# A change to a kernel

A Trainium2 kernel in raw Bass for eight cores. Each change is traced through the code before it is run; then its result is given, and at the end why.

## The inputs

From the reference program:

~~~python
kernel_name = 'mk_seq_postln_d1_jaxref_r4_c762b7'
~~~

The reference program's inputs, by name, type and shape, before any split over the cores:

~~~text
L0_attn_x: float32 [2, 2048, 256]
L0_attn_ln1_g: float32 [256]
L0_attn_ln1_b: float32 [256]
L0_attn_Wq: float32 [256, 1024]
L0_attn_Wk: float32 [256, 1024]
L0_attn_Wv: float32 [256, 1024]
L0_attn_Wo: float32 [1024, 256]
L0_attn_ln2_g: float32 [256]
L0_attn_ln2_b: float32 [256]
L0_attn_Wf1: float32 [256, 1024]
L0_attn_Wf2: float32 [1024, 256]
L0_ffn_q_w: float32 [256, 256]
L0_ffn_q_b: float32 [256]
L0_ffn_k_w: float32 [256, 128]
L0_ffn_k_b: float32 [128]
L0_ffn_v_w: float32 [256, 128]
L0_ffn_v_b: float32 [128]
L0_ffn_o_w: float32 [256, 256]
L0_ffn_o_b: float32 [256]
L0_ffn_router_w: float32 [256, 8]
L0_ffn_router_b: float32 [8]
L0_ffn_w1: float32 [8, 256, 512]
L0_ffn_b1: float32 [8, 512]
L0_ffn_w2: float32 [8, 512, 256]
L0_ffn_b2: float32 [8, 256]
~~~

## The kernel

This version passes the check below. Parts that the changes do not touch are left out, as marked.

~~~python
from contextlib import ExitStack
import concourse.bass as bass
from concourse import mybir
F32 = mybir.dt.float32
BF16 = mybir.dt.bfloat16
U32 = mybir.dt.uint32
F32R = mybir.dt.float32r
ACT = mybir.ActivationFunctionType
ALU = mybir.AluOpType
AX = mybir.AxisListType
P = 128
B, T, D = 2, 2048, 256
ST = 512
NT = ST // P
STEPS = T // ST
CORES = B * STEPS
DC = D // P
H = 16
DH = 64
PAIRS = H // 2
DF = 1024
FC = DF // P
LAT = D // 2
KPH = LAT // H
VW = KPH + 1
PARTS = 2
E = 8
EF = 2 * D
EC = EF // P
EPS_LN = 1e-5
EPS_DEN = 1e-6
def identity_matrix(eng, tile, done):
    eng.memset(tile, 0.0).then_inc(done, 1)
    eng.wait_ge(done, 1)
    eng.affine_select(out=tile, in_=tile, compare_op=ALU.not_equal, fill=1.0, base=0,
                      pattern=[[-1, P]], channel_multiplier=1).then_inc(done, 1)
class Steps:
    def __init__(self, sem):
        self.sem, self.n = sem, 0
    def mark(self, instruction):
        self.n += 1
        instruction.then_inc(self.sem, 1)
def linear_attention_stage(nc, a, scratch, x3_own):
    ctx = ExitStack()
    with ctx:
        def sb(name, shape, dt=F32):
            return ctx.enter_context(nc.sbuf_tensor(name, shape, dt))
        def bank(name):
            return ctx.enter_context(nc.psum_tensor(name, [P, 512], F32))
        def sem(name):
            return ctx.enter_context(nc.semaphore(name))
# ... lines 52 to 98 left out
        A = [bank("acc0"), bank("acc1")]
        TR = bank("turn")
        KQ = [bank("kq0"), bank("kq1")]
        Z = A + KQ
        QUERY_BANKS = Z + Z
        def query_bank(g, n):
            return NUM[n] if g == 0 and n < 2 else QUERY_BANKS[n]
        HIDDEN_BANKS = Z
        V2 = KQ[1]
        num_den = ctx.enter_context(nc.psum_tensor("num_den", [P, 1024], F32))
        NUM = [num_den[:, 512 * o:512 * o + 512] for o in range(2)]
        U = bank("upd")
        TURNED = [[TR, TR], [TR, NUM[1]], [TR, TR], NUM]
# ... lines 112 to 143 left out
        U_USES = 3 * NT
        FFN = [bank[:, 0:D] for bank in (NUM[0], NUM[1], U, TR)]
        SMALL = 16 * 8
        K_EARLY = 5
        block = ctx.enter_context(nc.Block())
        def by_chunk(t):
            return t.rearrange("(c p) n -> p c n", p=P)
        def staged(i):
            return kT[:, 4 * i:4 * i + 4, :].rearrange("p (c o) s -> p c (o s)", c=DC)
        xs = a["L0_attn_x"].rearrange("(n p) d -> p n d", p=P)
        @block.sync
        def _(sp):
# ... lines 156 to 165 left out
            def store_values(g):
                sp.wait_ge(v2_taken, g + 1)
                sp.dma_start(scratch["v"][:, g * NT:(g + 1) * NT, :], vst[:, :, :]).then_inc(v_stored, 16)
            sp.wait_ge(ones_made, 1)
            minus_ones = hidden_parts[:, :, :, :].rearrange("p a b s -> p (a b s)").bitcast(F32)
            sp.dma_start(scratch["k"][:, STACKED, :, :], minus_ones).then_inc(ones_stored, 16)
            sp.dma_start(scratch["q"][:, STACKED, :, :], minus_ones[:, 0:ST]).then_inc(ones_stored, 16)
            for g in range(STEPS + 1):
                if g < STEPS - 1:
                    store_values(g)
                sp.wait_ge(parts_ready, g + 1)
                for j in range(STACKED):
                    if g < STEPS:
                        sp.dma_start(scratch["k"][:, j, :, g * ST:(g + 1) * ST], parts[0][:, K_ROWS[j], :].bitcast(F32)).then_inc(parts_stored, 16)
                    else:
                        sp.dma_start(scratch["q"][:, j, :, :], parts[1][:, Q_ROWS[j], :].bitcast(F32)).then_inc(parts_stored, 16)
            store_values(STEPS - 1)
            sp.wait_ge(ones_stored, 16 * 2)
# ... lines 184 to 186 left out
        def _(pool):
# ... lines 188 to 190 left out
            pool.wait_ge(made, 2)
            pool.affine_select(out=ident[:, :], in_=ident[:, :], compare_op=ALU.not_equal, fill=1.0, base=0,
                               pattern=[[-1, P]], channel_multiplier=1).then_inc(made, 1)
            def root(k, g):
                pool.wait_ge(var_ready[k], g + 1)
                pool.tensor_tensor(rstd[:, :], var_eps[:, :], minus_half[:, :], ALU.pow).then_inc(rstd_ready[k], 1)
            def root1(k, tiles, done):
                pool.wait_ge(var_ready[k], done)
                pool.tensor_tensor(rstd1[:, tiles], var_eps1[:, tiles], minus_half[:, tiles], ALU.pow).then_inc(rstd_ready[k], 1)
            def load_x_norm(g):
                pool.wait_ge(norm_ready[0], g * NT)
                if g >= 3:
                    pool.wait_ge(proj_full, g - 2)
                    pool.wait_ge(v2_full, g - 2)
                pool.dma_start(x_norm[:, :, :], xs[:, g * NT:(g + 1) * NT, :]).then_inc(x_norm_ld, 16)
# ... lines 206 to 222 left out
            def load_x(g):
                pool.dma_start(x[:, :, :], xs[:, g * NT:(g + 1) * NT, :]).then_inc(x_ld, 16)
            def add_input(g):
                pool.wait_ge(norm_ready[1], g * NT + NT)
                pool.tensor_tensor(x1[:, :, :], x1[:, :, :], x[:, :, :], ALU.add).then_inc(skip_ready, 1)
                pool.wait_ge(skip_ready, g + 1)
# ... lines 229 to 244 left out
            pool.wait_ge(made, 4)
            pool.affine_select(out=causal[:, :], in_=causal[:, :], compare_op=ALU.is_ge, fill=0.0, base=0,
                               pattern=[[1, P]], channel_multiplier=-1).then_inc(made, 1)
            pool.wait_ge(made, 5)
# ... lines 249 to 252 left out
        W_ALL = 16 * 5
        @block.vector
        def _(v):
# ... lines 256 to 266 left out
            def split_feat(g, c):
                v.wait_ge(norm_taken[0], g * DC + c + 1)
                if g:
                    v.wait_ge(v_full, g * 2 * NT)
                own.mark(v.tensor_copy(feat_parts[:, 0, c, :], feat[:, c, :]))
                v.wait_ge(dve, own.n)
                v.tensor_tensor(feat_parts[:, 1, c, :], feat[:, c, :], feat_parts[:, 0, c, :], ALU.subtract).then_inc(feat_split, 1)
# ... lines 274 to 281 left out
            def normalise(k, g, src, dst):
                v.wait_ge(rstd_ready[k], g + 1)
                for t in range(NT):
                    v.tensor_scalar(dst[:, t, :], src(t), meanvar[:, t, 0:1], rstd[:, t:t + 1],
                                    ALU.subtract, ALU.mult).then_inc(norm_ready[k], 1)
# ... lines 287 to 296 left out
            def residual_statistics(g, tiles):
                statistics1(1, tiles, u_taken, lambda t: g * U_USES + (3 * t + 3 if t < NT - 1 else U_USES))
            def normalise1(k, tiles, done):
                v.wait_ge(rstd_ready[k], done)
                for t in tiles:
                    v.tensor_scalar(x3[:, t, :], y_tile(t), meanvar1[:, t, 0:1], rstd1[:, t:t + 1],
                                    ALU.subtract, ALU.mult).then_inc(norm_ready[k], 1)
            def phi_keys(g, n):
                v.wait_ge(k_exp, g * PAIRS + n + 1)
                v.scalar_tensor_tensor(kT[:, n, :], Z[n % 4][:, :], 0.0, ex[:, n % 2, :], ALU.max, ALU.add).then_inc(k_phi, 1)
            def phi_queries(g, n):
                v.wait_ge(q_exp, g * PAIRS + n + 1)
                v.scalar_tensor_tensor(qT[:, n, :], query_bank(g, n)[:, :], 0.0, ex[:, n % 2, :], ALU.max, ALU.add).then_inc(q_phi, 1)
            def mask(g, ch, q):
                v.wait_ge(kq_full, g * 16 + 4 * ch + q + 1)
                if g >= 2 and ch == 0 and q == 2:
                    v.wait_ge(v_stored, 16 * (g - 1))
                v.tensor_tensor(att[:, 8 * (q // 2) + q % 2:8 * (q // 2) + 8:2, :], KQ[q % 2][:, :].rearrange("p (h s) -> p h s", h=4),
                                causal[:, :].rearrange("p (o s) -> p o s", o=1).broadcast_to([P, 4, P]), ALU.mult).then_inc(masked, 1)
# ... lines 316 to 337 left out
            def residual(g, ch, use):
                v.wait_ge(u_full, g * U_USES + use + 1)
                if ch == 0:
                    v.wait_ge(x_ld, g * 16 + 16)
                v.tensor_tensor(x1[:, ch, :], U[:, 0:D], x[:, ch, :], ALU.add).then_inc(u_taken, 1)
            def next_values(g):
                v.wait_ge(v2_full, g + 1)
                if g:
                    v.wait_ge(v_stored, 16 * g)
                v.tensor_tensor(vst[:, :, :], V2[:, :].rearrange("p (t n) -> p t n", t=NT),
                                vb[:, :].rearrange("p (o n) -> p o n", o=1).broadcast_to([P, NT, LAT]), ALU.add).then_inc(v2_taken, 1)
            def split_first(g):
                v.wait_ge(proj_taken, g + 1)
                if 0 < g < STEPS:
                    v.wait_ge(parts_stored, 16 * STACKED * g)
                place = g // STEPS
                own.mark(v.tensor_copy(parts[place][:, 0, :], proj[:, place, :]))
            def split_others(g):
                place = g // STEPS
                v.wait_ge(dve, own.n)
                v.tensor_tensor(parts[place][:, 1, :], proj[:, place, :], parts[place][:, 0, :],
                                ALU.subtract).then_inc(parts_ready, 1)
            def keep_own(g):
                v.wait_ge(norm_ready[2], g * NT + NT)
                mine = own_step[:, g:g + 1]
                if g == 0:
                    v.tensor_scalar(x3_own[:, :, :], x3[:, :, :], mine, None, ALU.mult).then_inc(own_added, 1)
                else:
                    v.wait_ge(own_added, g)
                    v.scalar_tensor_tensor(x3_own[:, :, :], x3[:, :, :], mine, x3_own[:, :, :],
                                           ALU.mult, ALU.add).then_inc(own_added, 1)
            def split_feat2(g):
                for c in range(DC):
                    v.wait_ge(norm_taken[1], g * DC + c + 1)
                    own.mark(v.tensor_copy(feat2_parts[:, 0, c, :], feat2[:, c, :]))
                    v.wait_ge(dve, own.n)
                    v.tensor_tensor(feat2_parts[:, 1, c, :], feat2[:, c, :], feat2_parts[:, 0, c, :],
                                    ALU.subtract).then_inc(feat2_split, 1)
# ... lines 376 to 386 left out
            def x_tile(t):
                return x_norm[:, t, :]
            def y_tile(t):
                return y[:, t, :]
# ... lines 391 to 505 left out
        def _(s):
            for dst, name in ((ln1g, "L0_attn_ln1_g"), (ln1b, "L0_attn_ln1_b"), (ln2g, "L0_attn_ln2_g"), (ln2b, "L0_attn_ln2_b")):
                s.dma_start(dst[:, :], a[name].rearrange("(c p) -> p c", p=P),
                            allow_slow_non_contiguous=True).then_inc(small_ld, 16)
            s.dma_start(qb[:, :], a["L0_ffn_q_b"].rearrange("(h e d) -> h e d", h=H, e=2)[:, 0, :]
                        .rearrange("h (d o) -> h d o", o=1), allow_slow_non_contiguous=True).then_inc(small_ld, 16)
            s.dma_start(kb[:, :], a["L0_ffn_k_b"].rearrange("(p o) -> p o", o=1), allow_slow_non_contiguous=True).then_inc(small_ld, 16)
            s.dma_start(own_step[:, :], a["own_step"]).then_inc(small_ld, 16)
            s.dma_start(vb[:, :], a["L0_ffn_v_b"].rearrange("(o n) -> o n", o=1).broadcast_to([P, LAT])).then_inc(small_ld, 16)
            s.wait_ge(small_ld, SMALL)
            def take_turned(k, g, c, dst, gain=None, shift=None):
                s.wait_ge(norm_turned[k], g * DC + c + 1)
                if gain is None:
                    s.activation(dst[:, c, :], TURNED[k][c][:, :], ACT.Copy).then_inc(norm_taken[k], 1)
                else:
                    s.activation(dst[:, c, :], TURNED[k][c][:, :], ACT.Identity, bias=shift[:, c:c + 1], scale=gain[:, c:c + 1])\
                     .then_inc(norm_taken[k], 1)
            def exponential(full, done, g, n, use, bank):
                s.wait_ge(full, g * PAIRS + n + 1)
                s.activation(ex[:, n % 2, :], bank[:, :], ACT.Relu, scale=-1.0).then_inc(below_ready, 1)
                s.wait_ge(below_ready, use + 1)
                s.activation(ex[:, n % 2, :], ex[:, n % 2, :], ACT.Exp, scale=-1.0).then_inc(done, 1)
            def keys(g, ns):
                for n in ns:
                    if n >= 2:
                        s.wait_ge(k_phi, g * PAIRS + n - 1)
                    exponential(k_full, k_exp, g, n, g * 2 * PAIRS + n, Z[n % 4])
            def take_projection(g, bias):
                s.wait_ge(proj_full, g + 1)
                if 0 < g < STEPS:
                    s.wait_ge(parts_ready, g)
                s.activation(proj[:, g // STEPS, :], A[g // STEPS][:, :], ACT.Identity, bias=bias[:, :]).then_inc(proj_taken, 1)
            def take_values(g, ch, half):
                s.wait_ge(v_full, g * 8 + 2 * ch + half + 1)
                s.activation(vt[:, 8 * half:8 * half + 8, 0:DH], A[half][:, :].rearrange("p (h d) -> p h d", h=8),
                             ACT.Copy).then_inc(v_taken, 1)
            def take_outputs(g, ch, half):
                s.wait_ge(o_turned, g * 8 + 2 * ch + half + 1)
                s.activation(oT[:, 4 * half:4 * half + 4, :].rearrange("p f s -> p (f s)"), TR[:, :],
                             ACT.Copy).then_inc(o_taken, 1)
# ... lines 546 to 599 left out
        def _(pe):
            def turn(blocks, full, into=TR):
                for i, block_in in enumerate(blocks):
                    last = pe.transpose(into[:, i * P:(i + 1) * P], block_in, ident[:, :])
                last.then_inc(full, 1)
            def turn_norm(k, g, c, src):
                if k < 3:
                    pe.wait_ge(norm_ready[k], g * NT + NT)
                if c and TURNED[k][c] is TURNED[k][c - 1]:
                    pe.wait_ge(norm_taken[k], g * DC + c)
                turn([src[:, t, c * P:(c + 1) * P] for t in range(NT)], norm_turned[k], TURNED[k][c])
            def project(dst, lhs, rhs, full, chunks=DC):
                for c in range(chunks):
                    last = pe.matmul(dst, lhs(c), rhs(c), start=(c == 0), stop=(c == chunks - 1))
                last.then_inc(full, 1)
            def split_project(dst, lhs, rhs, full):
                products = [(c, i, j) for c in range(DC) for i, j in ((0, 0), (0, 1), (1, 0))]
                for k, (c, i, j) in enumerate(products):
                    last = pe.matmul(dst, lhs(i, c), rhs(j, c), start=(k == 0), stop=(k == len(products) - 1))
                last.then_inc(full, 1)
            def pair_projection(w, n, into, full):
                split_project(into[:, :], lambda i, c: w[:, i, c, n * P:(n + 1) * P],
                              lambda j, c: feat_parts[:, j, c, :], full)
            def key_projection(g, n):
# ... lines 624 to 630 left out
            def query_projection(g, n):
                if n == (0 if g else 2):
                    pe.wait_ge(k_phi, g * PAIRS + PAIRS)
                for before in range(n):
                    if query_bank(g, before) is query_bank(g, n):
                        pe.wait_ge(q_phi, g * PAIRS + before + 1)
                pair_projection(wq, n, query_bank(g, n), q_full)
# ... lines 638 to 651 left out
            def values(g, ch, half):
                for c in range(DC):
                    value_products(g, ch, half, c)
# ... lines 655 to 662 left out
            def scores(g, ch, half):
# ... lines 664 to 667 left out
                for i in range(4):
                    pair = 4 * half + i
                    for o in range(2):
                        rows = slice(o * DH, (o + 1) * DH)
                        last = pe.matmul(KQ[o][:, i * P:(i + 1) * P], kT[rows, pair, ch * P:(ch + 1) * P],
                                         qT[rows, pair, ch * P:(ch + 1) * P], start=True, stop=True)
                        if i == 3:
                            last.then_inc(kq_full, 1)
            def free_update_bank(g, use):
                if use or g:
                    pe.wait_ge(u_taken, g * U_USES + use)
            def state_update(g, ch, half, use):
# ... lines 680 to 682 left out
                for i in range(4):
                    for o in range(2):
                        h = 8 * half + 2 * i + o
                        last = pe.matmul(U[o * DH:(o + 1) * DH, i * (DH + 1):(i + 1) * (DH + 1)], kt[:, h, :],
                                         vt[:, h, :], start=True, stop=True)
                last.then_inc(u_full, 1)
            def output_pair(g, ch, half, i):
# ... lines 690 to 699 left out
                pair = 4 * half + i
                into = NUM[i // 2][:, (i % 2) * 2 * (DH + 1):(i % 2 + 1) * 2 * (DH + 1)]
                pe.matmul(into, qT[:, pair, ch * P:(ch + 1) * P], state[:, pair, :, :].rearrange("p o w -> p (o w)"),
                          start=True, stop=False)
                for o in range(2):
                    last = pe.matmul(into[:, o * (DH + 1):(o + 1) * (DH + 1)], att[:, 2 * pair + o, :], vt[:, 2 * pair + o, :],
                                     start=False, stop=(o == 1))
                if i == 3:
                    last.then_inc(nd_full, 1)
            def outputs(g, ch, half):
                for i in range(4):
                    output_pair(g, ch, half, i)
# ... lines 712 to 724 left out
            def attention_out(g, ch, use):
                free_update_bank(g, use)
                if g == 0 and ch == 0:
                    pe.wait_ge(w_ld, W_ALL)
                pe.wait_ge(o_taken, g * 8 + 2 * ch + 2)
                project(U[:, 0:D], lambda c: oT[:, c, :], lambda c: wo[:, c, :], u_full, PAIRS)
            def next_values(g):
                pe.wait_ge(norm_taken[2], g * DC + DC)
                for t in range(NT):
                    for c in range(DC):
                        last = pe.matmul(V2[:, t * LAT:(t + 1) * LAT], feat3[:, c, t * P:(t + 1) * P], vw[:, c, :],
                                         start=(c == 0), stop=(c == DC - 1))
                last.then_inc(v2_full, 1)
            def next_keys(g, taken):
                pe.wait_ge(norm_taken[2], g * DC + DC)
                pe.wait_ge(v_taken, taken)
                project(A[0][:, :], lambda c: kw[:, c, :], lambda c: feat3[:, c, :], proj_full)
            def own_queries():
                pe.wait_ge(norm_taken[3], DC)
                project(A[1][:, :], lambda c: qw[:, c, :], lambda c: feat[:, c, :], proj_full)
# ... lines 745 to 748 left out
                    def turn_another(c):
                        if c == 0:
                            pe.wait_ge(keys_taken, g * 8 + 2 * ch + 2)
                        if ch == NT - 2 and not first:
                            turn_norm(2, g - 1, c, x3)
                        if ch == NT - 1 and not last:
                            turn_norm(0, g + 1, c, xn)
# ... lines 756 to 815 left out
                    split_project(HIDDEN_BANKS[j % 4][:, :], lambda i, c: wf1[:, i, c, j * P:(j + 1) * P],
                                  lambda i, c: feat2_parts[:, i, c, :], hidden_full)
                def hidden_out(j):
                    pe.wait_ge(hidden_split, g * FC + j + 1)
                    if j == 0:
                        pe.wait_ge(o_ready, g * 8 + 8)
                        pe.wait_ge(u_taken, g * U_USES + U_USES)
                        pe.wait_ge(norm_taken[1], g * DC + DC)
                    for t in range(NT):
                        for k, (h, w) in enumerate(((0, 0), (0, 1), (1, 0))):
                            last_mm = pe.matmul(FFN[t], hidden_parts[:, j % 2, h, t * P:(t + 1) * P], wf2[:, w, j, :],
                                                start=(j == 0 and k == 0), stop=(j == FC - 1 and k == 2))
                        if j == FC - 1:
                            last_mm.then_inc(ffn_full, 1)
                    if j < FC - 1:
                        last_mm.then_inc(hidden_used, 1)
                for j in range(4):
                    hidden(j)
                for j in range(4, FC):
                    hidden_out(j - 4)
                    hidden(j)
                for j in range(FC - 4, FC):
                    hidden_out(j)
                    if j >= FC - 3 and j < FC - 1 and not last:
                        query_projection(g + 1, j - FC + 3)
            pe.wait_ge(made, 3)
            for c in range(DC):
                turn_norm(0, 0, c, xn)
            for n in range(PAIRS):
                if n % 4 == 0:
                    pe.wait_ge(in_split[0], n + 4)
                key_projection(0, n)
            pe.wait_ge(in_split[1], 8)
            pe.wait_ge(set_up, 2)
            for g in range(STEPS):
                body(g, g == 0, g == STEPS - 1)
            for c in range(DC):
                turn_norm(2, STEPS - 1, c, x3)
            pe.wait_ge(own_added, STEPS)
            for c in range(DC):
                turn_norm(3, 0, c, x3_own)
            next_keys(STEPS - 1, STEPS * 8)
            own_queries()
            next_values(STEPS - 1)
KEY_TILES = T // P
RG = 32
GROUPS = P // RG
UNITS = 2 * NT
VM = 32
PARTIALS = P // VM
QUADS = KEY_TILES // PARTIALS
SETS = 4
FOUR = 4
PT = 10
SHIFT_BANKS = 3
K_ROWS, Q_ROWS = (0, 1, 0), (0, 0, 1)
STACKED = len(K_ROWS)
RAW_ROWS = STACKED * KPH
LEAD = UNITS + 6
TURNED_AFTER = 2
SUMMED_AFTER = 6
def raw_slot(h, u):
    turns = max(h - 1, 0) + (1 if h and u >= TURNED_AFTER else 0)
    sums = max(h - 3, 0) + (1 if h >= 3 and u >= SUMMED_AFTER else 0)
    return h * UNITS + u + turns + sums
def turn_slot(h):
    return raw_slot(h + 1, TURNED_AFTER) - 1 if h < H - 1 else raw_slot(H - 1, UNITS - 1) + 1
def sum_slot(h):
    return raw_slot(h + 3, SUMMED_AFTER) - 1 if h < H - 3 else turn_slot(H - 1) + 1 + h - (H - 3)
class ExpertConstants:
    def __init__(self, nc, ctx):
        def sb(name, shape, dt=F32):
            return ctx.enter_context(nc.sbuf_tensor(name, shape, dt))
        self.ow, self.rw = sb("ow", [P, D]), sb("rw", [P, DC, E])
        self.ob, self.b1 = sb("ob", [P, DC]), sb("b1", [P, E, EC])
        self.rb, self.b2 = sb("rb", [P, NT, E]), sb("b2", [E, D])
        self.ident = sb("c_ident", [P, P])
        self.iota_i, self.iota = sb("iota_i", [P, E], mybir.dt.int32), sb("iota", [P, E])
        self.minus_half = sb("c_minus_half", [P, 1])
        self.ao = sb("ao", [LAT, ST])
        self.ld = ctx.enter_context(nc.semaphore("c_ld"))
        self.made = ctx.enter_context(nc.semaphore("c_made"))
        self.LD = 16 * (5 + NT)
def load_expert_constants(sp, a, ec):
    sp.dma_start(ec.ow[:, :], a["L0_ffn_o_w"][0:LAT, :]).then_inc(ec.ld, 16)
    sp.dma_start(ec.rw[:, :, :], a["L0_ffn_router_w"].rearrange("(c p) e -> p c e", p=P)).then_inc(ec.ld, 16)
    sp.dma_start(ec.b2[:, :], a["L0_ffn_b2"]).then_inc(ec.ld, 16)
    sp.dma_start(ec.ob[:, :], a["L0_ffn_o_b"].rearrange("(c p) -> p c", p=P),
                 allow_slow_non_contiguous=True).then_inc(ec.ld, 16)
    sp.dma_start(ec.b1[:, :, :], a["L0_ffn_b1"].rearrange("e (j p) -> p e j", p=P),
                 allow_slow_non_contiguous=True).then_inc(ec.ld, 16)
    for t in range(NT):
        sp.dma_start(ec.rb[:, t, :], a["L0_ffn_router_b"].rearrange("(o n) -> o n", o=1).broadcast_to([P, E])).then_inc(ec.ld, 16)
def make_expert_constants(pool, ec):
    pool.iota(ec.iota_i[:, :], pattern=[[1, E]], base=0, channel_multiplier=0).then_inc(ec.made, 1)
    pool.wait_ge(ec.made, 3)
    pool.tensor_copy(ec.iota[:, :], ec.iota_i[:, :]).then_inc(ec.made, 1)
    pool.memset(ec.minus_half[:, :], -0.5).then_inc(ec.made, 1)
    pool.wait_ge(ec.made, 5)
    pool.wait_ge(ec.ld, ec.LD)
def softmax_attention_stage(nc, a, scratch, w1, w2, ec):
    ctx = ExitStack()
    with ctx:
        def sb(name, shape, dt=F32):
            return ctx.enter_context(nc.sbuf_tensor(name, shape, dt))
        def ps(name, shape, dt=F32):
            return ctx.enter_context(nc.psum_tensor(name, shape, dt))
        def sem(name):
            return ctx.enter_context(nc.semaphore(name))
        qs = sb("qs", [P, SETS, ST], F32R)
        ks = sb("ks", [P, SETS, ST], F32R)
        v_all = sb("v_all", [P, KEY_TILES, H, VW])
        w_in = sb("w_in", [P, 2, FOUR, 512])
        v_in = w_in[:, 1, :, :].rearrange("p i (c n) -> p (i c) n", n=LAT)
        pt = sb("pt", [P, PT, ST])
        tops = sb("tops", [P, 2, 2, NT])
        top = sb("top", [NT, 2, P])
        top_rows = sb("top_rows", [NT, 2, 2, P], F32R)
        av_out = sb("av_out", [P, 2, ST])
        pick = sb("pick", [P, VW])
        sums = sb("sums", [P, H, NT, VW])
        ao_rows = w_in[:, (E - 2) % 2, 0, :].rearrange("p (t h d) -> p t h d", t=NT, h=H)
        shares = sb("shares", [P, H, NT, 1])
        S1 = [ps(f"raw{i}", [P, 1024]) for i in range(2)]
        S2 = [ps(f"shifted{i}", [P, 512]) for i in range(SHIFT_BANKS)]
        AV = ps("av", [P, 512])
        AO_TURNED = S2[0]
        stack_ld = [sem(f"stack_ld{h}") for h in range(H)]
        shift_ld = [sem(f"shift_ld{i}") for i in range(2)]
        w_ld = [sem(f"b_w_ld{i}") for i in range(2)]
        w_split = sem("w_split")
        picked, av_clear = sem("picked"), sem("av_clear")
        v_ld, v_set = sem("v_ld"), sem("v_set")
        slot_full, slot_taken = sem("slot_full"), sem("slot_taken")
        rows_high, rows_ready = sem("rows_high"), sem("rows_ready")
        shifted_full, exp_done = sem("shifted_full"), sem("exp_done")
        av_quad, av_taken = sem("av_quad"), sem("av_taken")
        shares_ready, ao_ready, ao_turned = sem("shares_ready"), sem("ao_ready"), sem("ao_turned")
        block = ctx.enter_context(nc.Block())
        STACK_LD = 16 * 2
        SHIFT_LD = 16 * 2 * GROUPS
        UNIT_SPLITS = 2 * FOUR
        @block.sync
        def _(sp):
            def load_stack(h):
                if h >= SETS:
                    sp.wait_ge(shifted_full, (h - SETS + 1) * KEY_TILES)
                sp.dma_start(qs[:, h % SETS, :].bitcast(F32), scratch["q"][h].rearrange("j d s -> (j d) s")
                             .rearrange("(o r) s -> o r s", o=1).broadcast_to([GROUPS, RG, ST])).then_inc(stack_ld[h], 16)
                sp.dma_start(ks[:, h % SETS, :].bitcast(F32), scratch["k"][h].rearrange("j d (g s) -> g (j d) s", g=GROUPS))\
                  .then_inc(stack_ld[h], 16)
            def load_shift(h):
                sp.wait_ge(rows_ready, h + 1)
                for g in range(GROUPS):
                    for i in range(2):
                        row = g * RG + RAW_ROWS + i
                        sp.dma_start(qs[row:row + 1, h % SETS, :].rearrange("o (t s) -> o t s", s=P).bitcast(F32),
                                     top_rows[:, h % 2, i, :].bitcast(F32)).then_inc(shift_ld[h % 2], 16)
            def load_weights(e):
                if e >= 2:
                    sp.wait_ge(w_split, (e - 1) * UNIT_SPLITS)
                elif e == 1:
                    sp.wait_ge(v_set, 2)
                sp.dma_start(w_in[:, e % 2, 0:2, :], a["L0_ffn_w1"][e].rearrange("(c p) n -> p c n", p=P)).then_inc(w_ld[e % 2], 16)
                sp.dma_start(w_in[:, e % 2, 2:4, :].rearrange("p i (j d) -> p (i j) d", d=D),
                             a["L0_ffn_w2"][e].rearrange("(j p) d -> p j d", p=P)).then_inc(w_ld[e % 2], 16)
            load_stack(0)
            sp.dma_start(v_in, scratch["v"]).then_inc(v_ld, 16)
            for h in range(1, SETS):
                load_stack(h)
            load_weights(0)
            load_expert_constants(sp, a, ec)
            load_weights(1)
            for h in range(H):
                load_shift(h)
                if h + SETS - 1 < H and h:
                    load_stack(h + SETS - 1)
                if h >= 2 and h % 2 == 0 and h // 2 + 1 < E:
                    load_weights(h // 2 + 1)
        @block.gpsimd
        def _(pool):
            pool.memset(v_all[:, :, :, :], 1.0).then_inc(v_set, 1)
            pool.memset(ec.ident[:, :], 0.0).then_inc(ec.made, 1)
            pool.wait_ge(ec.made, 1)
            pool.affine_select(out=ec.ident[:, :], in_=ec.ident[:, :], compare_op=ALU.not_equal, fill=1.0, base=0,
                               pattern=[[-1, P]], channel_multiplier=1).then_inc(ec.made, 1)
            pool.wait_ge(v_set, 1)
            pool.wait_ge(v_ld, 16)
            pool.tensor_copy(v_all[:, :, :, 0:KPH].rearrange("p c h d -> p (c h) d"),
                             v_in.rearrange("p c (h d) -> p (c h) d", d=KPH)).then_inc(v_set, 1)
            pool.memset(pick[:, :], 0.0).then_inc(picked, 1)
            for q in range(PARTIALS):
                pool.wait_ge(picked, q + 1)
                pool.affine_select(out=pick[:, :], in_=pick[:, :], compare_op=ALU.not_equal, fill=1.0, base=-q * VM,
                                   pattern=[[-1, VW]], channel_multiplier=1).then_inc(picked, 1)
            def split_weights(n):
                e, u = divmod(n, FOUR)
                if u == 0:
                    pool.wait_ge(w_ld[e % 2], 32 * (e // 2 + 1))
                w = w1[:, e, u, :, :] if u < 2 else w2[:, e, u - 2, :, :]
                pool.tensor_copy(w[:, 0, :], w_in[:, e % 2, u, :]).then_inc(w_split, 1)
                pool.wait_ge(w_split, n * 2 + 1)
                pool.tensor_tensor(w[:, 1, :], w_in[:, e % 2, u, :], w[:, 0, :], ALU.subtract).then_inc(w_split, 1)
            def split_tops(h):
                pool.wait_ge(slot_taken, turn_slot(h) + 1)
                if h >= 2:
                    pool.wait_ge(shift_ld[h % 2], h // 2 * SHIFT_LD)
                high, low = (top_rows[:, h % 2, i, :] for i in range(2))
                pool.tensor_copy(high, top[:, h % 2, :]).then_inc(rows_high, 1)
                pool.wait_ge(rows_high, h + 1)
                pool.tensor_tensor(low, top[:, h % 2, :], high, ALU.subtract).then_inc(rows_ready, 1)
            done = 0
            for h in range(H):
                split_tops(h)
                upto = min(E * FOUR, (h + 1) * E * FOUR // (H - 1))
                for n in range(done, upto):
                    split_weights(n)
                done = upto
            make_expert_constants(pool, ec)
        @block.vector
        def _(v):
            v.memset(AV[:, :], 0.0).then_inc(av_clear, 1)
            def maxima(h, u):
                tile, half = divmod(u, 2)
                n = raw_slot(h, u)
                v.wait_ge(slot_full, n + 1)
                v.tensor_reduce(tops[:, h % 2, half, tile:tile + 1], S1[n % 2][:, :], axis=AX.X, op=ALU.max).then_inc(slot_taken, 1)
            def take_rows(h):
                n = turn_slot(h)
                if h >= 2:
                    v.wait_ge(rows_ready, h - 1)
                v.wait_ge(slot_full, n + 1)
                v.tensor_reduce(top[:, h % 2, :], S1[n % 2][0:NT, 0:2 * P].rearrange("t (f s) -> t s f", f=2),
                                axis=AX.X, op=ALU.max).then_inc(slot_taken, 1)
            def take_sums(h):
                n = sum_slot(h)
                v.wait_ge(slot_full, n + 1)
                v.tensor_copy(sums[:, h, :, :], S1[n % 2][:, 0:NT * VW].rearrange("p (t w) -> p t w", t=NT)).then_inc(slot_taken, 1)
            def weigh_outputs(heads, count, done):
                v.wait_ge(slot_taken, sum_slot(heads.stop - 1) + 1)
                v.reciprocal(shares[:, heads, :, :], sums[:, heads, :, KPH:VW]).then_inc(shares_ready, 1)
                v.wait_ge(shares_ready, done)
                v.tensor_tensor(ao_rows[:, :, heads, :].rearrange("p t h d -> p h t d"), sums[:, heads, :, 0:KPH],
                                shares[:, heads, :, :].broadcast_to([P, count, NT, KPH]), ALU.mult).then_inc(ao_ready, 1)
            for h in range(H):
                for u in range(UNITS):
                    if h and u == TURNED_AFTER:
                        take_rows(h - 1)
                    if h >= 3 and u == SUMMED_AFTER:
                        take_sums(h - 3)
                    maxima(h, u)
            take_rows(H - 1)
            take_sums(H - 3)
            take_sums(H - 2)
            v.wait_ge(w_split, (E - 1) * UNIT_SPLITS)
            weigh_outputs(slice(0, H - 1), H - 1, 1)
            take_sums(H - 1)
            weigh_outputs(slice(H - 1, H), 1, 2)
            v.wait_ge(ao_turned, 1)
            v.tensor_copy(ec.ao[:, :], AO_TURNED[:, :]).then_inc(av_clear, 1)
            v.wait_ge(av_clear, 2)
        @block.scalar
        def _(s):
            def take_output(h):
                s.wait_ge(av_quad, (h + 1) * QUADS)
                if h >= 2:
                    s.wait_ge(slot_full, sum_slot(h - 2) + 1)
                s.activation(av_out[:, h % 2, :], AV[:, :], ACT.Copy).then_inc(av_taken, 1)
            for r in range(H * KEY_TILES):
                s.wait_ge(shifted_full, r + 1)
                if r >= PT:
                    s.wait_ge(av_quad, (r - PT) // PARTIALS + 1)
                s.activation(pt[:, r % PT, :], S2[r % SHIFT_BANKS][:, :], ACT.Exp, scale=KPH ** -0.5).then_inc(exp_done, 1)
                if r % KEY_TILES == 2 and r >= KEY_TILES:
                    take_output(r // KEY_TILES - 1)
            take_output(H - 1)
        @block.tensor
        def _(pe):
            def free_slot(n):
                if n >= 2:
                    pe.wait_ge(slot_taken, n - 1)
                return S1[n % 2]
            def raw(h, u):
                tile, half = divmod(u, 2)
                if u == 0:
                    pe.wait_ge(stack_ld[h], STACK_LD)
                into = free_slot(raw_slot(h, u))
                for part in range(2):
                    g = 2 * half + part
                    rows = slice(g * RG, g * RG + RAW_ROWS)
                    last = pe.matmul(into[:, part * 512:(part + 1) * 512], qs[rows, h % SETS, tile * P:(tile + 1) * P],
                                     ks[rows, h % SETS, :], start=True, stop=True)
                last.then_inc(slot_full, 1)
            def turn_tops(h):
                pe.wait_ge(slot_taken, raw_slot(h, UNITS - 1) + 1)
                into = free_slot(turn_slot(h))
                if h == 0:
                    pe.wait_ge(ec.made, 2)
                for half in range(2):
                    last = pe.transpose(into[0:NT, half * P:(half + 1) * P], tops[:, h % 2, half, :], ec.ident[:, :])
                last.then_inc(slot_full, 1)
            def sum_parts(h):
                pe.wait_ge(av_taken, h + 1)
                into = free_slot(sum_slot(h))
                if h == 0:
                    pe.wait_ge(picked, PARTIALS + 1)
                for t in range(NT):
                    last = pe.matmul(into[:, t * VW:(t + 1) * VW], av_out[:, h % 2, t * P:(t + 1) * P], pick[:, :],
                                     start=True, stop=True)
                last.then_inc(slot_full, 1)
            def ahead(i):
                h, u = divmod(i, UNITS)
                if h < H:
                    raw(h, u)
                if 1 <= h <= H and u == TURNED_AFTER - 1:
                    turn_tops(h - 1)
                if 3 <= h <= H + 1 and u == SUMMED_AFTER - 1:
                    sum_parts(h - 3)
            def shifted(r):
                if r >= H * KEY_TILES:
                    return
                h, c = divmod(r, KEY_TILES)
                i, g = divmod(c, GROUPS)
                if c == 0:
                    pe.wait_ge(shift_ld[h % 2], (h // 2 + 1) * SHIFT_LD)
                if r >= SHIFT_BANKS:
                    pe.wait_ge(exp_done, r - SHIFT_BANKS + 1)
                rows = slice(g * RG, g * RG + RAW_ROWS + 2)
                pe.matmul(S2[r % SHIFT_BANKS][:, :], ks[rows, h % SETS, i * P:(i + 1) * P], qs[rows, h % SETS, :],
                          start=True, stop=True).then_inc(shifted_full, 1)
            def weigh(k):
                h, quad = divmod(k, QUADS)
                if k == 0:
                    pe.wait_ge(av_clear, 1)
                    pe.wait_ge(v_set, 2)
                if quad == 0 and h:
                    pe.wait_ge(av_taken, h)
                for q in range(PARTIALS):
                    r = k * PARTIALS + q
                    pe.wait_ge(exp_done, r + 1)
                    last = pe.matmul(AV[q * VM:q * VM + VW, :], v_all[:, q * (T // GROUPS // P) + quad, h, :],
                                     pt[:, r % PT, :], start=(quad == 0), stop=(quad == QUADS - 1))
                last.then_inc(av_quad, 1)
            for i in range(LEAD):
                ahead(i)
            shifted(0)
            shifted(1)
            for k in range(H * QUADS):
                at = k * PARTIALS
                shifted(at + 2)
                ahead(LEAD + 2 * k)
                shifted(at + 3)
                if k:
                    weigh(k - 1)
                shifted(at + 4)
                ahead(LEAD + 2 * k + 1)
                shifted(at + 5)
            weigh(H * QUADS - 1)
            sum_parts(H - 1)
            pe.wait_ge(ao_ready, 2)
            for t in range(NT):
                last = pe.transpose(AO_TURNED[:, t * P:(t + 1) * P], ao_rows[:, t, :, :].rearrange("p h d -> p (h d)"), ec.ident[:, :])
            last.then_inc(ao_turned, 1)
def experts_stage(nc, scratch, ec, x3, w1, w2, out):
    ctx = ExitStack()
    with ctx:
        def sb(name, shape, dt=F32):
            return ctx.enter_context(nc.sbuf_tensor(name, shape, dt))
        def bank(name):
            return ctx.enter_context(nc.psum_tensor(name, [P, 512], F32))
        def sem(name):
            return ctx.enter_context(nc.semaphore(name))
        ow, rw, ob, b1, rb, b2 = ec.ow, ec.rw, ec.ob, ec.b1, ec.rb, ec.b2
        ident, iota, minus_half = ec.ident, ec.iota, ec.minus_half
        aoT = ec.ao
        moe, res = sb("moe", [P, NT, D]), sb("res", [P, NT, D])
        mlaT = sb("mlaT", [P, DC, ST])
        mla_parts = sb("mla_parts", [P, 2, DC, ST], F32R)
        logits = sb("logits", [P, NT, E])
        probs = sb("probs", [P, NT, E])
        small = sb("small", [P, NT])
        weight_sum = sb("weight_sum", [P, NT])
        best = sb("best", [P, NT, 8])
        best_at = sb("best_at", [P, NT, 8], U32)
        at_f = sb("at_f", [P, NT, 2])
        weight = sb("weight", [P, NT, 2])
        chosen = sb("chosen", [P, 2, NT, E])
        comb = sb("comb", [P, NT, E])
        combT = sb("combT", [E, ST])
        gelu = sb("gelu", [P, 2, ST])
        h1 = sb("h1", [P, 2, 2, EC, ST], F32R)
        stats = sb("c_stats", [P, NT, 6])
        meanvar = sb("c_meanvar", [P, NT, 2])
        var_eps, rstd = sb("c_var_eps", [P, NT]), sb("c_rstd", [P, NT])
        A = [bank("h1_0"), bank("h1_1")]
        H2 = [bank(f"h2_{t}") for t in range(NT)]
        R, CT = bank("router"), bank("comb_ps")
        out_stored = sem("out_stored")
        acc_full, acc_taken = sem("c_acc_full"), sem("c_acc_taken")
        mla_split = sem("mla_split")
        h1_split = sem("h1_split")
        h2_full, h2_taken = sem("h2_full"), sem("h2_taken")
        logits_full, logits_ready, exp_ready, comb_ready = (sem(n) for n in ("logits_full", "logits_ready", "c_exp", "comb_ready"))
        combT_full, combT_ready = sem("combT_full"), sem("combT_ready")
        var_ready, rstd_ready, res_ready = sem("c_var"), sem("c_rstd_ready"), sem("res_ready")
        dve = sem("c_dve")
        A_USES, H2_USES = DC + E * EC, (E + 1) * NT
        BIAS_AT = 3
        def h2_use(e):
            return NT * (BIAS_AT if e is None else e + (e >= BIAS_AT))
        PRODUCTS = ((0, 0), (0, 1), (1, 0))
        block = ctx.enter_context(nc.Block())
        @block.gpsimd
        def _(pool):
            for t in range(NT):
                pool.wait_ge(var_ready, t + 1)
                pool.tensor_tensor(rstd[:, t:t + 1], var_eps[:, t:t + 1], minus_half[:, :], ALU.pow).then_inc(rstd_ready, 1)
        @block.sync
        def _(sp):
            outs = out.rearrange("(n p) d -> p n d", p=P)
            for t in range(NT):
                sp.wait_ge(res_ready, t + 1)
                sp.dma_start(outs[:, t, :], res[:, t, :]).then_inc(out_stored, 16)
            sp.wait_ge(out_stored, 16 * NT)
        @block.vector
        def _(v):
            own = Steps(dve)
            def step(instruction):
                own.mark(instruction)
                v.wait_ge(dve, own.n)
            def by_expert(column):
                return column.rearrange("p (t o) -> p t o", o=1).broadcast_to([P, NT, E])
            def split(high, low, src, done):
                step(v.tensor_copy(high, src))
                v.tensor_tensor(low, src, high, ALU.subtract).then_inc(done, 1)
            def split_mla():
                for c in range(DC):
                    v.wait_ge(acc_taken, c + 1)
                    split(mla_parts[:, 0, c, :], mla_parts[:, 1, c, :], mlaT[:, c, :], mla_split)
            def split_hidden(e, j):
                v.wait_ge(acc_taken, DC + e * EC + j + 1)
                if e >= 2 and j == 0:
                    v.wait_ge(h2_full, h2_use(e - 2) + NT)
                split(h1[:, e % 2, 0, j, :], h1[:, e % 2, 1, j, :], gelu[:, j % 2, :], h1_split)
            def route():
                v.wait_ge(logits_full, 1)
                step(v.tensor_tensor(logits[:, :, :], R[:, 0:NT * E].rearrange("p (t e) -> p t e", t=NT), rb[:, :, :], ALU.add))
                step(v.tensor_reduce(small[:, :], logits[:, :, :], axis=AX.X, op=ALU.max))
                v.tensor_tensor(logits[:, :, :], logits[:, :, :], by_expert(small[:, :]), ALU.subtract).then_inc(logits_ready, 1)
                v.wait_ge(exp_ready, 1)
                step(v.tensor_reduce(small[:, :], probs[:, :, :], axis=AX.X, op=ALU.add))
                step(v.reciprocal(small[:, :], small[:, :]))
                own.mark(v.tensor_tensor(probs[:, :, :], probs[:, :, :], by_expert(small[:, :]), ALU.mult))
                v.wait_ge(dve, own.n)
                for t in range(NT):
                    own.mark(v.max(best[:, t, :], probs[:, t, :]))
# ... lines 1272 to 1286 left out
            def combine(e):
                if e == 0:
                    v.wait_ge(comb_ready, 1)
                for t in range(NT):
                    combine_tile(e, t)
# ... lines 1292 to 1304 left out
            def weights():
                v.tensor_tensor(comb[:, :, :], chosen[:, 0, :, :], chosen[:, 1, :, :], ALU.add).then_inc(comb_ready, 1)
            def twice_input():
                step(v.tensor_tensor(x3[:, :, :], x3[:, :, :], x3[:, :, :], ALU.add))
            def statistics(t):
                v.wait_ge(h2_taken, H2_USES - NT + t + 1)
                step(v.scalar_tensor_tensor(res[:, t, :], moe[:, t, :], 0.3, x3[:, t, :], ALU.mult, ALU.add))
                step(v.bn_stats(stats[:, t, :], res[:, t, :]))
                step(v.bn_aggr(meanvar[:, t, :], stats[:, t, :]))
                v.tensor_scalar(var_eps[:, t:t + 1], meanvar[:, t, 1:2], EPS_LN, None, ALU.add).then_inc(var_ready, 1)
            def normalise(t):
                v.wait_ge(rstd_ready, t + 1)
                v.tensor_scalar(res[:, t, :], res[:, t, :], meanvar[:, t, 0:1], rstd[:, t:t + 1],
                                ALU.subtract, ALU.mult).then_inc(res_ready, 1)
            split_mla()
            route()
            weights()
            for e in range(E):
                for j in range(EC):
                    split_hidden(e, j)
                if e == BIAS_AT - 1:
                    v.wait_ge(combT_full, 1)
                    v.tensor_copy(combT[:, :], CT[0:E, :]).then_inc(combT_ready, 1)
                if e == BIAS_AT + 1:
                    combine(None)
                if e >= 1:
                    combine(e - 1)
            twice_input()
            for t in range(NT):
                combine_tile(E - 1, t)
                statistics(t)
                if t:
                    normalise(t - 1)
            normalise(NT - 1)
        @block.scalar
        def _(s):
            for c in range(DC):
                s.wait_ge(acc_full, c + 1)
                s.activation(mlaT[:, c, :], A[c][:, :], ACT.Identity, bias=ob[:, c:c + 1]).then_inc(acc_taken, 1)
            s.wait_ge(logits_ready, 1)
            s.activation(probs[:, :, :], logits[:, :, :], ACT.Exp).then_inc(exp_ready, 1)
            for e in range(E):
                for j in range(EC):
                    chunk = e * EC + j
                    s.wait_ge(acc_full, DC + chunk + 1)
                    if chunk >= 2:
                        s.wait_ge(h1_split, chunk - 1)
                    s.activation(gelu[:, j % 2, :], A[j % 2][:, :], ACT.Gelu, bias=b1[:, e, j:j + 1]).then_inc(acc_taken, 1)
        @block.tensor
        def _(pe):
            def front():
                for c in range(DC):
                    pe.matmul(A[c][:, :], ow[:, c * P:(c + 1) * P], aoT[:, :], start=True, stop=True).then_inc(acc_full, 1)
                pe.wait_ge(acc_taken, DC)
                for t in range(NT):
                    for c in range(DC):
                        last = pe.matmul(R[:, t * E:(t + 1) * E], mlaT[:, c, t * P:(t + 1) * P], rw[:, c, :],
                                         start=(c == 0), stop=(c == DC - 1))
                last.then_inc(logits_full, 1)
            def hidden(e):
                for j in range(EC):
                    pe.wait_ge(acc_taken, DC + e * EC + j - 1)
                    for c in range(DC):
                        if e == 0 and j == 0:
                            pe.wait_ge(mla_split, c + 1)
                        for i, (w, m) in enumerate(PRODUCTS):
                            last = pe.matmul(A[j % 2][:, :], w1[:, e, c, w, j * P:(j + 1) * P], mla_parts[:, m, c, :],
                                             start=(c == 0 and i == 0), stop=(c == DC - 1 and i == len(PRODUCTS) - 1))
                    last.then_inc(acc_full, 1)
            def free_h2(use):
                if use >= NT:
                    pe.wait_ge(h2_taken, use - NT + 1)
            def turn_weights():
                pe.wait_ge(comb_ready, 1)
                for t in range(NT):
                    last = pe.transpose(CT[0:E, t * P:(t + 1) * P], comb[:, t, :], ident[:, :])
                last.then_inc(combT_full, 1)
            def second_biases():
                pe.wait_ge(combT_ready, 1)
                for t in range(NT):
                    free_h2(h2_use(None) + t)
                    pe.matmul(H2[t][:, 0:D], combT[:, t * P:(t + 1) * P], b2[:, :], start=True, stop=True).then_inc(h2_full, 1)
            def expert_out(e):
                pe.wait_ge(h1_split, (e + 1) * EC)
                for t in range(NT):
                    free_h2(h2_use(e) + t)
                    for j in range(EC):
                        for i, (h, w) in enumerate(PRODUCTS):
                            last = pe.matmul(H2[t][:, 0:D], h1[:, e % 2, h, j, t * P:(t + 1) * P],
                                             w2[:, e, j // 2, w, (j % 2) * D:(j % 2 + 1) * D],
                                             start=(j == 0 and i == 0), stop=(j == EC - 1 and i == len(PRODUCTS) - 1))
                    last.then_inc(h2_full, 1)
            front()
            hidden(0)
            for e in range(1, E):
                hidden(e)
                expert_out(e - 1)
                if e == BIAS_AT - 1:
                    turn_weights()
                if e == BIAS_AT:
                    second_biases()
            expert_out(E - 1)
def post_ln_block(nc, a, out):
    scratch = {
        "k": nc.dram_tensor("k_parts", [H, STACKED + 1, KPH, T], F32).ap(),
        "v": nc.dram_tensor("v_scratch", [P, T // P, LAT], F32).ap(),
        "q": nc.dram_tensor("q_parts", [H, STACKED + 1, KPH, ST], F32).ap(),
    }
    with nc.sbuf_tensor("x3_own", [P, NT, D], F32) as x3_own:
        linear_attention_stage(nc, a, scratch, x3_own)
        with (
            nc.sbuf_tensor("w1", [P, E, DC, 2, EF], F32R) as w1,
            nc.sbuf_tensor("w2", [P, E, 2, 2, EF], F32R) as w2,
            ExitStack() as small,
        ):
            ec = ExpertConstants(nc, small)
            softmax_attention_stage(nc, a, scratch, w1, w2, ec)
            experts_stage(nc, scratch, ec, x3_own, w1, w2, out)
_WEIGHTS = ["L0_attn_" + n for n in ("ln1_g", "ln1_b", "Wq", "Wk", "Wv", "Wo", "ln2_g", "ln2_b", "Wf1", "Wf2")] + \
           ["L0_ffn_" + n for n in ("q_w", "q_b", "k_w", "k_b", "v_w", "v_b", "o_w", "o_b", "router_w", "router_b",
                                    "w1", "b1", "w2", "b2")]
def kernel(**inputs):
    import numpy as np
    import concourse.bacc as bacc
    from concourse.bass_utils import run_bass_kernel_spmd
    nc = bacc.Bacc("TRN2", target_bir_lowering=False, num_devices=CORES)
    weights = {f"in_{name}": np.ascontiguousarray(inputs[name]) for name in _WEIGHTS}
    aps = {name: nc.dram_tensor(f"in_{name}", weights[f"in_{name}"].shape, F32, kind="ExternalInput").ap()
           for name in _WEIGHTS}
    aps["L0_attn_x"] = nc.dram_tensor("in_x", [T, D], F32, kind="ExternalInput").ap()
    aps["own_step"] = nc.dram_tensor("in_own_step", [P, STEPS], F32, kind="ExternalInput").ap()
    out = nc.dram_tensor("out", [ST, D], F32, kind="ExternalOutput").ap()
    post_ln_block(nc, aps, out)
    x = np.asarray(inputs["L0_attn_x"])
    in_maps = []
    for core in range(CORES):
        batch, step = divmod(core, STEPS)
        own_step = np.zeros((P, STEPS), np.float32)
        own_step[:, step] = 1.0
        in_maps.append({**weights, "in_x": np.ascontiguousarray(x[batch]), "in_own_step": own_step})
    r = run_bass_kernel_spmd(nc, in_maps, core_ids=list(range(CORES)))
    return np.concatenate([r.results[core]["out"] for core in range(CORES)]).reshape(B, T, D)
~~~

## The check

Each version is built for the chip and then run in the instruction-level simulator with its race detector on. The run must end, and the outputs must be finite and agree with the reference within bounds. A version can fail by a data race, a semaphore race, a deadlock, NaN or inf, wrong values, a read of memory that it has not written, or a refusal by the build. The simulator fills memory that was never written with NaN and refuses most reads of bytes that still belong to an earlier tile. The race detector takes semaphore waits and drains, with what follows from them, as order. Queue order serves between TensorE's matmuls and transposes, except in the row-tile case below; on another engine it does not order a compute instruction's write after an earlier compute instruction's read, whatever the distance. It also counts as data races, when nothing orders them, two engines on one PSUM bank and 32-partition quadrant, reads included; two matmuls from different row tiles of one tiling mode into one bank and quadrant; and two Pool instructions in which different Q7 cores both read or both write the same 16 partitions, the cores being counted from each operand's start partition. A wait on an engine's compute instruction covers its earlier compute instructions. Most reads of SBUF or PSUM bytes last written under another tensor's name are refused, padding included.

## Change 1, to the kernel above

~~~diff
--- before.py
+++ after.py
@@ -913,7 +913,7 @@
     pool.memset(ec.minus_half[:, :], -0.5).then_inc(ec.made, 1)
     pool.wait_ge(ec.made, 5)
     pool.wait_ge(ec.ld, ec.LD)
-def softmax_attention_stage(nc, a, scratch, w1, w2, ec):
+def softmax_attention_stage(nc, a, scratch, w1, w2, ec, x3_own):
     ctx = ExitStack()
     with ctx:
         def sb(name, shape, dt=F32):
@@ -980,8 +980,10 @@
                 sp.dma_start(w_in[:, e % 2, 2:4, :].rearrange("p i (j d) -> p (i j) d", d=D),
                              a["L0_ffn_w2"][e].rearrange("(j p) d -> p j d", p=P)).then_inc(w_ld[e % 2], 16)
             load_stack(0)
+            sp.wait_ge(stack_ld[0], STACK_LD)
+            load_stack(1)
             sp.dma_start(v_in, scratch["v"]).then_inc(v_ld, 16)
-            for h in range(1, SETS):
+            for h in range(2, SETS):
                 load_stack(h)
             load_weights(0)
             load_expert_constants(sp, a, ec)
@@ -1156,8 +1158,17 @@
                     last = pe.matmul(AV[q * VM:q * VM + VW, :], v_all[:, q * (T // GROUPS // P) + quad, h, :],
                                      pt[:, r % PT, :], start=(quad == 0), stop=(quad == QUADS - 1))
                 last.then_inc(av_quad, 1)
+            def keep_warm():
+                pe.matmul(S2[0][:, :], x3_own[:, 0, 0:P], x3_own[:, 0:2, :].rearrange("p t d -> p (t d)"), start=True, stop=True)
+            def fill(k):
+                h, u = divmod(LEAD + 2 * k + 1, UNITS)
+                if h < H:
+                    into = free_slot(raw_slot(h, u))
+                    now = (k + 1) // QUADS
+                    pe.matmul(into[:, 0:512], ks[:, now % SETS, 0:P], qs[:, now % SETS, :], start=True, stop=True)
             for i in range(LEAD):
                 ahead(i)
+                keep_warm()
             shifted(0)
             shifted(1)
             for k in range(H * QUADS):
@@ -1168,6 +1179,7 @@
                 if k:
                     weigh(k - 1)
                 shifted(at + 4)
+                fill(k)
                 ahead(LEAD + 2 * k + 1)
                 shifted(at + 5)
             weigh(H * QUADS - 1)
@@ -1418,7 +1430,7 @@
             ExitStack() as small,
         ):
             ec = ExpertConstants(nc, small)
-            softmax_attention_stage(nc, a, scratch, w1, w2, ec)
+            softmax_attention_stage(nc, a, scratch, w1, w2, ec, x3_own)
             experts_stage(nc, scratch, ec, x3_own, w1, w2, out)
 _WEIGHTS = ["L0_attn_" + n for n in ("ln1_g", "ln1_b", "Wq", "Wk", "Wv", "Wo", "ln2_g", "ln2_b", "Wf1", "Wf2")] + \
            ["L0_ffn_" + n for n in ("q_w", "q_b", "k_w", "k_b", "v_w", "v_b", "o_w", "o_b", "router_w", "router_b",
~~~

### Trace

**Step 1. The diff, hunk by hunk.**
- `softmax_attention_stage` gains the parameter `x3_own`, and the call in `post_ln_block` passes it (SBUF [128, 4, 256], F32).
- SP queue: after `load_stack(0)` come `sp.wait_ge(stack_ld[0], STACK_LD)` and `load_stack(1)`. The later loop starts at 2. Touches `qs`, `ks`, `stack_ld`.
- `keep_warm()`: matmul from `x3_own` into `S2[0]`, after each of the LEAD calls of `ahead`.
- `fill(k)`: matmul from all 128 partitions of `ks` and `qs`, set `now % SETS`, into columns 0:512 of a slot of `S1`. It sits between `shifted(at + 4)` and `ahead(LEAD + 2 * k + 1)`. It waits through `free_slot` and increments nothing.

**Step 2. Constants.** LAT = 128, KPH = 8, STACKED = 3, RAW_ROWS = 24, RG = 32, GROUPS = 4, UNITS = 8, LEAD = 14, KEY_TILES = 16, QUADS = 4, PARTIALS = 4, SETS = 4, STACK_LD = 32, SHIFT_LD = 16·2·4 = 128.

**Step 3. SP order.** Could the new wait never be met, or be met early? `load_stack(0)` issues two DMAs of 16 each on `stack_ld[0]`, and nothing else increments it. The wait for 32 needs both in full. `load_stack(0)` and `load_stack(1)` have h < SETS, so they wait on no compute engine. Heads 0 and 1, then 2 and 3 through `range(2, SETS)`, are loaded once each. The V load merely moves behind head 1, and `v_ld` keeps its single producer. Nothing before this wait depends on PE, so there is no cycle.

**Step 4. `keep_warm`: operands.** The stationary operand is `x3_own[:, 0, 0:P]`, 128 × 128. The moving operand is tiles 0 and 1 flattened, 2·256 = 512 columns and contiguous. The output is 512 fp32, one 2 KiB bank. F32 on both sides is also what `mlaT` and `rw` use. `start=True, stop=True`, so nothing accumulates.
Who wrote `x3_own`? `keep_own(g)` writes all of it on VectorE: g = 0 with `tensor_scalar`, the rest with `scalar_tensor_tensor`. PE did `pe.wait_ge(own_added, STEPS)` in the first stage, so the bytes are written under that name and ordered. The next writer is `twice_input` in the experts stage. VectorE reaches it after `v.wait_ge(ao_turned, 1)`, and that increment is on a PE transpose issued after every `keep_warm`.

**Step 5. `keep_warm` on bank S2[0]: does an older user still touch it?** The first call follows `raw(0, 0)`, which waits for `stack_ld[0]` at 32. SP issued those DMAs after `store_values(STEPS - 1)`, which waits for `v2_taken` at 4, the VectorE read of the last `v2_full`. SP also waited for the last `parts_ready`, which follows `proj_taken` on ScalarE. The visible closing PSUM readers of stage one are therefore done. Lines at the end of some first-stage queues are left out, and no claim rests on them.

**Step 6. `keep_warm` against the readers of S2[0].** The 14 writes are followed by `shifted(0)`, which overwrites all 512 columns on all 128 partitions with `start=True`. ScalarE reads only after `shifted_full` ≥ 1, and that PE increment covers the earlier PE instructions. The value read is the one from `shifted(0)`, since the Trainium skill's TensorE page says matmuls start and complete in program order. `keep_warm` is never called again, so it cannot meet ScalarE's read of tile 3 or the transposed output.

**Step 7. Row tiles.** Does a 128-row matmul followed by a 32-row one in the same bank count as a collision? `keep_warm` uses rows 0–127. `shifted(0)` uses rows 0–25, tile 0 of the 32-row mode. The race rule names two different row tiles of one tiling mode. These are two different modes, and the full-height tile contains the small one. The 14 `keep_warm` writes share a single tile. The pair is outside the stated rule. The same holds for `fill` (128 rows) before `raw` (rows 64–87 into bank half 0), examined below. This is the least comfortable closure.

**Step 8. `fill`: which slot?** `h, u = divmod(15 + 2k, 8)`. For k = 0: (1, 7). The following `ahead(15)` starts with `raw(1, 7)`, so both call `free_slot(raw_slot(1, 7))`. raw_slot(1, 7) = 8 + 7 + 0 + 1 = 16, and both wait for `slot_taken` ≥ 15, that is, slot 14 read. Slot 14 shares `S1[0]` with 16, so the old contents are consumed before `fill` writes.
Middle, k = 20: 55 gives (6, 7). raw_slot = 48 + 7 + (5 + 1) + (3 + 1) = 65, wait 64, bank pair `S1[1]`. Slot 63 has been read.
Last, k = 56: 127 gives (15, 7). From k = 57, h = 16 and `fill` does nothing.
u is always odd, so `raw` would not wait on `stack_ld` there. The wait moves only across one matmul, and its producer is a slot already issued. Turn slots are issued after u = 1 and sum slots after u = 5, both before the raw slot that follows them. No deadlock arises.

**Step 9. `fill`: do its values leak?** `raw` then writes columns 0:512 and 512:1024 with `start=True`. VectorE waits for `slot_full` ≥ n + 1, incremented by the last matmul of `raw`, later than `fill` in PE order. `fill` has no increment, so slot counts stay intact. The maxima see only `raw`'s scores.

**Step 10. `fill`: are all 128 partitions written?** `raw` reads 24 rows per group and `shifted` 26, so rows 26–31 are new reads. `load_stack` copies `(j d)` with j over STACKED + 1 = 4, d over 8: 32 rows in each of 4 groups, for both `qs` and `ks`. DRAM row block 3 comes from `scratch["k"][:, STACKED, :, :]` and the matching q store, covered by `sp.wait_ge(ones_stored, 16 * 2)`. So no byte is unwritten. Both operands stay F32R, shapes 128 × 128 and 128 × 512.

**Step 11. `fill` against `load_shift`, which writes rows 24 and 25 of `qs`.** now = (k + 1)//4. The preceding `shifted(4k + 4)` has h = (4k + 4)//16 = (k + 1)//4, the same head. k = 0: head 0, waited at `shifted(0)`. k = 3: `shifted(16)`, c = 0, waits `shift_ld[1]` ≥ 128, and `fill(3)` reads set 1. k = 56: now = 14, waited at `shifted(224)` for `shift_ld[0]` ≥ 8·128. The full count is demanded each time, which means landed data. `stack_ld[now]` was waited at `raw(now, 0)`, far ahead.

**Step 12. `fill` against the reload of the set.** `load_stack(now + 4)` waits for `shifted_full` ≥ (now + 1)·16. The last `fill` of a head comes at tile 4k + 4 ≡ 12 mod 16, and `shifted(4k + 5)`, still the same head, follows. E.g. `fill(2)` reads set 0 after tile 12; reload needs tile 15. PE's increment on tile 15 covers `fill(2)`. The later `load_shift` of that set follows by `rows_ready`, which depends on the reloaded head's maxima.

**Step 13. Weighing.** No fault was found. The riskiest accesses are `fill`'s full-height read of `qs`, closed by `pe.wait_ge(shift_ld[h % 2], (h // 2 + 1) * SHIFT_LD)` and by the tile that follows it, and the mixed tiling modes in one bank, which the collision rule does not name. Both new matmuls are overwritten before any reader. The forecast is that the version passes.

Verdict before the run: it passes the check (chance of passing: 88 in 100).

### Result

The version passed the check. It also gave the right result on a Trainium2 chip.

## Why change 1 passed

A near version failed with a data race:

~~~text
RaceCondition: Single-core race (core 0)
READ(qs) without proper synchronization with prior op WRITE(qs) that updates stack_ld4 to 16, but this READ only waited on stack_ld4 >= 0. The prior op is SDMA packets on HWDGE queue of SP (qSPDynamicHW) engines 0,1,2,3 (#67 on engine 0).
Prior Instruction I-5341 :  SP DMACopy wait:S[shifted_full]>=16 out=[dt.float32@qs_set:[[2048, 128], [1, 1], [1, 512]]] in=[dt.float32@q_parts_set+65536:[[0, 4], [512, 32], [1, 512]]] queue=qSPDynamicHW mode=Copy oob_is_err=True cce_op=AluOpType.bypass single_packet=False ant_dge_precooked=False  update:S[stack_ld4]+=16
[cut]
~~~

From that version to this one:

~~~diff
--- before.py
+++ after.py
@@ -1165,5 +1165,5 @@
                 if h < H:
                     into = free_slot(raw_slot(h, u))
-                    now = k // QUADS
+                    now = (k + 1) // QUADS
                     pe.matmul(into[:, 0:512], ks[:, now % SETS, 0:P], qs[:, now % SETS, :], start=True, stop=True)
             for i in range(LEAD):
~~~

The tightest point is which set `fill(k)` reads. It runs just after `shifted(at + 4)` with at = 4k, so at k = 3 tile 16, the first of head 1, has been issued and so has tile 15. `load_stack(4)` waits only for `shifted_full` ≥ (4 − 4 + 1)·16 = 16, which tile 15 meets, and then rewrites set 4 % 4 = 0.

The near version had `now = k // QUADS`. At k = 3 that gives 3 // 4 = 0, so `fill(3)` read set 0 after the increment that releases it. The message fits: the writer is the SP copy with `wait:S[shifted_full]>=16` updating `stack_ld4`, and the read waited only for `stack_ld4 >= 0`. The part shown does not print the reading instruction. Only the set that `fill` reads differs between the two versions, and `fill(3)` is the one fill of head 0 issued after tile 15, so the read is `fill(3)`.

`now = (k + 1) // QUADS` gives 1 there. The last fill that reads set 0 for head 0 is k = 2, after tile 12; tiles 13 to 15 follow, so the count 16 covers it. The new set is ready too: `shifted(16)` waited for `shift_ld[1]` ≥ 128, and `raw(1, 0)` for `stack_ld[1]`.

The deciding rule comes from the code's release count and the message: a buffer's last reader must precede the increment that lets it be refilled.

The trace in hindsight. The forecast was right. Step 12 decided it: it placed the last `fill` of a head at tile 12 mod 16, before the tile that releases the set, and step 11 showed that the next head's set is loaded and shifted by k = 3. The recount agrees: slots 16 and 65, last k = 56, rows 64 to 87 for `raw` with u = 7. Step 7 left open whether a 128-row matmul and a 32-row one in the same bank collide; the simulator pass settles it for the detector, and the right result on the chip shows no harm in that run. Step 5 noted left-out lines at the ends of first-stage queues, and the clean run leaves no conflict there.

To carry over. When an extra read of a rotating buffer is added to a software-pipelined loop, compute its buffer index from the work already issued at that point, and check at the head boundary that the read precedes the increment that frees the buffer.
